# A change to a kernel

A Trainium2 kernel in raw Bass. Each change is traced through the code before it is run; then its result is given, and at the end why.

## The inputs

The reference program's inputs, by name, type and shape:

~~~text
L0_attn_x: float32 [4, 1024, 128]
L0_attn_time_decay: float32 [1, 1, 128]
L0_attn_time_first: float32 [1, 1, 128]
L0_attn_time_mix_k: float32 [1, 1, 128]
L0_attn_time_mix_v: float32 [1, 1, 128]
L0_attn_time_mix_r: float32 [1, 1, 128]
L0_attn_Wk: float32 [128, 128]
L0_attn_Wv: float32 [128, 128]
L0_attn_Wr: float32 [128, 128]
L0_attn_Wo: float32 [128, 128]
L0_ffn_w_gate: int32 [384, 128]
L0_ffn_w_up: int32 [384, 128]
L0_ffn_w_down: int32 [128, 384]
L1_attn_Wq: float32 [128, 128]
L1_attn_bq: float32 [128]
L1_attn_Wk: float32 [128, 128]
L1_attn_bk: float32 [128]
L1_attn_Wv: float32 [128, 128]
L1_attn_bv: float32 [128]
L1_attn_Wo: float32 [128, 128]
L1_attn_bo: float32 [128]
L1_ffn_ln_gamma: float32 [128]
L1_ffn_ln_beta: float32 [128]
L1_ffn_abel_w: float32 [128, 128]
L1_ffn_abel_b: float32 [128]
L1_ffn_moe_gate_w: float32 [128, 8]
L1_ffn_moe_gate_b: float32 [8]
L1_ffn_ew1: float32 [8, 128, 256]
L1_ffn_eb1: float32 [8, 256]
L1_ffn_ew2: float32 [8, 256, 128]
L1_ffn_eb2: float32 [8, 128]
L1_ffn_gens: float32 [3, 128, 128]
L1_ffn_gc_w: float32 [256, 1]
L1_ffn_gc_b: float32 [1]
~~~

## The kernel

This version passes the check below. Parts that the changes do not touch are left out, as marked.

~~~python
from contextlib import ExitStack
import concourse.bass as bass
from concourse import mybir
ALU = mybir.AluOpType
ACT = mybir.ActivationFunctionType
F32 = mybir.dt.float32
F16 = mybir.dt.float16
BF16 = mybir.dt.bfloat16
I32 = mybir.dt.int32
U32 = mybir.dt.uint32
AX = mybir.AxisListType
RMAX = bass.bass_isa.ReduceOp.max
P = 128
TILES = 4
# ... lines 15 to 17 left out
QSCALE = 1.0 / 127.0
WS = 64.0
# ... lines 20 to 27 left out
    before = [v for v in range(u) if MM1_BANK[v] == MM1_BANK[u]]
# ... lines 29 to 31 left out
def after(eng, sem, count):
    if isinstance(count, int) and count <= 0:
        return
    eng.wait_ge(sem, count)
# ... lines 36 to 39 left out
class Chain:
    def __init__(self, eng, sem, per_chunk=0):
        self.eng, self.sem, self.per_chunk = eng, sem, per_chunk
# ... lines 43 to 45 left out
    def link(self, instruction, wait=None):
        instruction.then_inc(self.sem, 1)
        self.n += 1
        if wait:
            wait(self.eng, self.sem, self.base + self.n)
        else:
            self.eng.wait_ge(self.sem, self.base + self.n)
    def close(self):
        assert self.n == self.per_chunk, (self.n, self.per_chunk)
def pipeline(eng, first, chunks, step, led=False):
    if not led:
        step(first - 1, 1, True, False, False)
    step(first, 0, True, True, False)
    with eng.Fori(0, (chunks - 2) // 2) as m:
        step(2 * m + (first + 1), 1, True, True, True)
        step(2 * m + (first + 2), 0, True, True, True)
    step(first + chunks - 1, 1, False, True, True)
    step(first + chunks, 0, False, False, True)
def deep_pipeline(eng, first, chunks, step):
    step(first - 2, 0, True, False, False, False)
    step(first - 1, 1, True, True, False, False)
    step(first, 0, True, True, True, False)
    with eng.Fori(0, (chunks - 4) // 2) as m:
        step(2 * m + (first + 1), 1, True, True, True, True)
        step(2 * m + (first + 2), 0, True, True, True, True)
    step(first + chunks - 3, 1, True, True, True, True)
    step(first + chunks - 2, 0, False, True, True, True)
    step(first + chunks - 1, 1, False, False, True, True)
    step(first + chunks, 0, False, False, False, True)
class Arena:
    def __init__(self, whole):
        self.whole, self.used = whole, 0
    def take(self, dims, dt=F32, parts=P):
# ... lines 79 to 82 left out
        view = self.whole[0:parts, self.used:self.used + words]
        self.used += words
        assert self.used <= self.whole.shape[1], self.used
# ... lines 86 to 92 left out
def macaron_kernel(nc, ins, out):
    B, T, C = ins["L0_attn_x"].shape
    TOK = B * T
    NCH = TOK // CH
    NT = TOK // P
    HB = ins["L0_ffn_w_gate"].shape[0] // P
    E, _, EH = ins["L1_ffn_ew1"].shape
    EB = EH // P
    NU = E * EB
# ... lines 102 to 104 left out
    with ctx:
# ... lines 106 to 108 left out
        def sem(name):
            return ctx.enter_context(nc.semaphore(name))
        psum = ctx.enter_context(nc.psum_tensor("bank", [P, 8 * CH], F32))
        bank = [psum[:, i * CH:(i + 1) * CH] for i in range(8)]
        X = sb("X", [P, NT * P])
# ... lines 114 to 116 left out
        spare = sb("spare", [P, 4])
# ... lines 118 to 123 left out
        rstd = sb("rstd", [P, NT])
# ... lines 125 to 127 left out
        rr = sb("rr", [P, NT])
        nbias2 = sb("nbias2", [P, NT])
        keep = sb("keep", [P, NT])
        shift = sb("shift", [P, NT])
# ... lines 132 to 137 left out
        abhi = sb("abhi", [P, P], F16)
        ablo = sb("ablo", [P, P], F16)
# ... lines 140 to 142 left out
        abel_b = sb("abel_b", [P, 1])
# ... lines 144 to 154 left out
        gc12 = sb("gc12", [P, 1])
# ... lines 156 to 171 left out
        Z = sb("Z", [P, 2, CH])
# ... lines 173 to 175 left out
        f0.xhi = a.take([2, CH], F16)
        f0.xlo = a.take([2, CH], F16)
# ... lines 178 to 199 left out
        tm.r0 = a.take([CH])
        tm.t = a.take([CH])
# ... lines 202 to 207 stand in the diff
        sm.wa = a.take([4, P])
        sm.ew1 = a.take([NU, P])
        sm.ew2 = a.take([NU, P])
        sm.ab = a.take([P])
# ... lines 212 to 215 left out
        sm.rr = a.take([NROT, 2 * P])
# ... lines 217 to 219 left out
        sm.blkT = a.take([NU // TILES, CH])
        sm.bias = a.take([CH], parts=3)
# ... lines 222 to 225 left out
        mo = Buffers()
        mo.xn = a.take([CH])
        mo.xhi = a.take([2, CH], F16)
        mo.xlo = a.take([2, CH], F16)
        mo.wB = a.take([2, E, CH])
        mo.hw = a.take([4, CH])
        mo.hhi = a.take([8, CH], F16)
        mo.hlo = a.take([8, CH], F16)
        mo.ab = a.take([2, CH])
        mo.dm = a.take([CH])
        mo.g0 = a.take([2, CH])
        mo.gs = a.take([CH])
        mo.r = a.take([CH])
        mo.lgs = a.take([TILES, E])
        mo.top = a.take([TILES, E])
        mo.topi = a.take([TILES, E], U32)
        mo.topf = a.take([TILES, E])
        mo.dtop = a.take([TILES])
        mo.th = a.take([TILES])
        mo.eq = a.take([2, TILES, E])
# ... lines 246 to 251 stand in the diff
        fl.xT = a.take([CH])
        fl.qk = a.take([2, 2 * CH])
# ... lines 254 to 315 left out
        S0.bias = S0.pool
        S0.bias_rows = sem("setup_bias_rows")
        S0.place = sem("setup_place")
        LN = Semaphores()
        LN.var = sem("norm_var")
        LN.dve = sem("norm_dve")
        LN.pool = sem("norm_pool")
        LN.rstd = sem("norm_rstd")
        LN.bn = sem("norm_bn")
        FF = Semaphores()
        FF.z = sem("ffn_z")
        FF.tr = sem("ffn_tr")
        FF.x = sem("ffn_x")
        FF.xhi = sem("ffn_xhi")
        FF.xlo = sem("ffn_xlo")
# ... lines 331 to 340 left out
        TM.tr = sem("mix_tr")
# ... lines 342 to 360 left out
        MO = Semaphores()
        MO.z = sem("moe_z")
        MO.tr = sem("moe_tr")
        MO.x = sem("moe_x")
        MO.own = sem("moe_own")
        MO.xhi = sem("moe_xhi")
        MO.xlo = sem("moe_xlo")
        MO.xn = sem("moe_xn")
        MO.logits = sem("moe_logits")
        MO.dtop = sem("moe_dtop")
        MO.th = sem("moe_th")
# ... lines 372 to 378 stand in the diff
        MO.gelu = sem("moe_gelu")
        MO.wd = sem("moe_wd")
        MO.wB = [sem(f"moe_wB{k}") for k in range(E // 2)]
        MO.hw = sem("moe_hw")
        MO.hhi = sem("moe_hhi")
        MO.hlo = sem("moe_hlo")
        MO.mm2 = sem("moe_mm2")
        MO.dm = sem("moe_dm")
        MO.gate = sem("moe_gate")
        MO.tg = sem("moe_tg")
        MO.zadd = sem("moe_zadd")
        MO.m = sem("moe_m")
        MO.g0 = sem("moe_g0")
        MO.gs = sem("moe_gs")
        MO.r = sem("moe_r")
        MO.rT = sem("moe_rT")
        FL = Semaphores()
        FL.z = sem("flow_z")
        FL.tr = sem("flow_tr")
# ... lines 398 to 441 left out
        CREDIT = 1
        def wait_apart(eng, sem, count, word=0):
            eng.wait_ge(sem, count)
            eng.memset(spare[:, word:word + 1], 0.0)
        def tile_of(c, t, number):
            return t * NCH + c if number in STRIDED else c * TILES + t
        def chunk_cols(view, chunks, number):
            if number in STRIDED:
                return view.rearrange("p (b n) -> p b n", b=TILES)[:, :, chunks]
            return view[:, chunks.start * TILES:chunks.stop * TILES]
        def stages(eng, ffn0, mixing, experts, flow, ahead):
            eng.wait_ge(S0.consts, N_CONST)
            eng.wait_ge(S0.x_first, 16)
            eng.wait_ge(S0.x_rest, 16 * (NCH - 1))
# ... lines 456 to 458 left out
            eng.wait_ge(FF.x, NCH + CREDIT)
            mixing(TM, 0, 2)
            ahead(FF, NCH, 3)
            eng.wait_ge(TM.x, NCH + CREDIT)
            ffn0(FF, NCH, 3)
            ahead(MO, 0, 4)
            eng.wait_ge(FF.x, 2 * NCH + CREDIT)
            eng.wait_ge(S0.flo, NU // TILES + 1)
# ... lines 467 to 473 stand in the diff
            experts(MO, NCH, 6)
        stored = ctx.enter_context(nc.semaphore("stored"))
        x_tiles = ins["L0_attn_x"].rearrange("b (t p) c -> p (b t) c", p=P)
        out_tiles = out.rearrange("b (t p) c -> p (b t) c", p=P)
        X3 = X[:, :].rearrange("p (t c) -> p t c", c=P)
        wrows = nc.dram_tensor("wrows", [2, E, CH], F32).ap()
        out_parts = out.rearrange("b (n p) c -> p b n c", p=P)
        X4 = X[:, :].rearrange("p (b n c) -> p b n c", b=TILES, c=P)
        block = ctx.enter_context(nc.Block())
        @block.sync
        def _(sp):
            sp.dma_start(sm.G, ins["L1_ffn_gens"].rearrange("r p c -> p r c")).then_inc(S0.w_gens, 16)
            for k, name in enumerate(("gate", "up")):
                sp.dma_start(sm.wi[:, k, :].rearrange("p (j d) -> p j d", d=P),
                             ins[f"L0_ffn_w_{name}"].rearrange("(j p) d -> p j d", p=P)).then_inc(S0.w_ffn0, 16)
            sp.dma_start(sm.wi[:, 2, :], ins["L0_ffn_w_down"]).then_inc(S0.w_ffn0, 16)
            sp.dma_start(X3[:, 0:TILES, :], x_tiles[:, 0:TILES, :]).then_inc(S0.x_first, 16)
            for k, name in enumerate(("Wk", "Wv", "Wr", "Wo")):
                sp.dma_start(sm.wa[:, k, :], ins[f"L0_attn_{name}"]).then_inc(S0.w_attn0, 16)
# ... lines 493 to 499 left out
            for half in (slice(0, NU // 2), slice(NU // 2, NU)):
                sp.dma_start(sm.ew2[:, half, :], ew2_rows[:, half, :]).then_inc(S0.w_ew2, 16)
# ... lines 502 to 515 left out
            for dst, src in moe_loads:
                sp.dma_start(dst, src).then_inc(S0.w_moe, 16)
            for k, name in enumerate(("Wq", "Wk", "Wv", "Wo")):
                sp.dma_start(fw[:, k, :], ins[f"L1_attn_{name}"]).then_inc(S0.w_flow, 16)
            for k, name in enumerate(("bq", "bk", "bv", "bo")):
                for r in range(3):
                    sp.dma_start(sm.bias[r:r + 1, k * P:(k + 1) * P],
                                 ins[f"L1_attn_{name}"].rearrange("(o c) -> o c", o=1)).then_inc(S0.w_flow, 16)
            def routes(c):
                sp.wait_ge(MO.wT, c + 1)
                for k in range(E // 2):
                    after(sp, MO.wB[k], 16 * c)
                sp.dma_start(wrows[c % 2], mo.wT[0:E, c % 2, :]).then_inc(MO.wd, 16)
                sp.wait_ge(MO.wd, 16 * (c + 1))
                after(sp, MO.hw, NU * (c - 1))
                for k in range(E // 2):
                    sp.dma_start(mo.wB[:, c % 2, 2 * k:2 * k + 2, :],
                                 wrows[c % 2, 2 * k:2 * k + 2, :].partition_broadcast(P)).then_inc(MO.wB[k], 16)
            for c in range(NCH):
                routes(c)
            routes(NCH)
# ... lines 537 to 543 stand in the diff
        def _(pool):
            def setup():
                pool.memset(ident[:, :], 0.0).then_inc(S0.pool, 1)
# ... lines 547 to 605 left out
            def rstd_part(S, number, n):
                def link(instruction):
                    norm_chain.link(instruction)
                chunks = (slice(0, 1), slice(1, NCH - 1), slice(NCH - 1, NCH))[n]
# ... lines 610 to 614 left out
                if S is MO:
                    link(pool.tensor_tensor(part(r2), part(rstd), part(rstd), ALU.mult))
# ... lines 617 to 619 left out
                    link(pool.tensor_tensor(part(rr), part(rstd), part(v2), ALU.mult))
                    link(pool.tensor_tensor(part(nbias2), part(nmean), part(rr), ALU.mult))
                    link(pool.tensor_scalar(part(keep), part(rstd), 0.5, 1.0, ALU.mult, ALU.add))
                    link(pool.tensor_scalar(part(shift), part(nbias), 0.5, None, ALU.mult))
                pool.memset(pool_spare[:, :], 0.0).then_inc(LN.rstd, 1)
# ... lines 625 to 631 left out
            def ahead(S, first, number):
                for n in range(1 if number == 1 else 0, 3):
                    pool.wait_ge(LN.var, 2 * number - (n < 2))
# ... lines 635 to 640 stand in the diff
                        for j in range(HB):
                            u = HB * p + j
                            pool.wait_ge(S.hhi, HB * i + j + 1)
                            pool.tensor_tensor(f0.hlo[:, u, :], f0.h[:, u % 2, :], f0.hhi[:, u, :],
                                               ALU.subtract).then_inc(S.hlo, 1)
                        if number == FOLD.stage and not lag:
                            low_fold((0, 1))
                        if number == FOLD.stage and not lead:
                            low_fold((2, 3))
                pipeline(pool, first, NCH, step, led=number == 1)
            def mixing(S, first, number):
                pool.wait_ge(S.init, 1)
                def step(i, p, far, lead, mid, lag):
                    o = p * CH
                    if mid:
                        e1 = tm.ex[:, 4 * p + 2, :]
                        pool.wait_ge(S.ex, 2 * i + 2)
                        pool.wait_ge(S.scans, 2 * i + 1)
                        pool.tensor_tensor(tm.n2, e1, tm.SB[:, o:o + CH], ALU.mult).then_inc(S.n12, 1)
                        pool.wait_ge(S.scans, 2 * i + 2)
                        pool.tensor_tensor(tm.n1, e1, tm.SA[:, o:o + CH], ALU.mult).then_inc(S.n12, 1)
                        pool.wait_ge(S.n12, 2 * i + 2)
                        pool.wait_ge(S.e2v, i + 1)
                        pool.tensor_tensor(tm.num, tm.n1, tm.e2v, ALU.add).then_inc(S.num, 1)
                        pool.wait_ge(S.num, 3 * i + 1)
                        pool.wait_ge(S.sr, i + 1)
                        pool.tensor_tensor(tm.ns, tm.num, tm.sr[:, p, :], ALU.mult).then_inc(S.num, 1)
                        pool.wait_ge(S.num, 3 * i + 2)
                        pool.wait_ge(S.dex, 2 * i + 2)
# ... lines 670 to 682 stand in the diff
            def flow(S, first, number):
                pool.wait_ge(S0.bias_rows, CH // (2 * P) + 2 * TILES)
# ... lines 685 to 723 left out
        def _(act):
            A = act.activation
            def setup():
                act.wait_ge(S0.gtp, 1)
                A(sm.GT.rearrange("p a b -> p (a b)"), bank[6][:, 0:NROT * P], ACT.Copy).then_inc(S0.gt, 1)
                for k in range(3):
                    act.wait_ge(S0.trf, k + 1)
                    A(f0hi[:, k, :], bank[k][:, 0:HB * P], ACT.Copy).then_inc(S0.f0hi, 1)
# ... lines 732 to 740 left out
                for r in range(NROT):
                    act.wait_ge(S0.gtp, r + 2)
                    A(sm.rr[:, r, P:2 * P], bank[5 + r][:, P:2 * P], ACT.Copy).then_inc(S0.gt, 1)
                act.wait_ge(FF.tr, 1)
                A(f0.xhi[:, 0, :], bank[0][:, :], ACT.Copy).then_inc(FF.xhi, 1)
                act.wait_ge(S0.w_moe, 16 * N_MOE)
                act.wait_ge(S0.folds, 1)
                A(ew1hi[:, :, :], sm.ew1, ACT.Identity, scale=gamma_s[:, 0:1]).then_inc(S0.e1hi, 1)
                A(abhi[:, :], sm.ab, ACT.Identity, scale=gamma_s[:, 0:1]).then_inc(S0.e1hi, 1)
            def fold_a():
                act.wait_ge(S0.small, 1)
                A(sm.eb2T, bank[FOLD.m][:, 0:E], ACT.Copy).then_inc(S0.eb2T, 1)
                for g in range(NU // TILES):
                    act.wait_ge(S0.ft, g + 1)
                    A(sm.blkT[:, g, :], bank[FOLD.turn[g]][:, :], ACT.Copy).then_inc(S0.fT, 1)
                    if g == 0:
                        act.wait_ge(S0.mtp, 1)
                        A(sm.MT, bank[FOLD.m][:, 0:P], ACT.Copy).then_inc(S0.mt, 1)
                    if g == 1:
                        act.wait_ge(S0.mtp, 2)
                        A(sm.R, bank[FOLD.m][:, 0:P], ACT.Copy).then_inc(S0.mt, 1)
            def fold_b():
                for g in range(NU // TILES):
# ... lines 764 to 766 left out
                    A(sm.blkT[:, g, :], bank[FOLD.out[g % 2]][:, :], ACT.Copy, scale=WS).then_inc(S0.fhi, 1)
                act.wait_ge(S0.fm, NU // TILES + 1)
                act.wait_ge(S0.consts, N_CONST)
                A(ebw[0:E, :], bank[FOLD.small][0:E, P:2 * P], ACT.Copy, scale=WS).then_inc(S0.fhi, 1)
            def normalise(c, zp, sem, first, number, tiles=range(TILES)):
                scale, bias = (rr, nbias2) if number in (4, 6) else (rstd, nbias)
                if tiles[0] == 0 and isinstance(c, int) and c < first + 2:
                    early = 0 if c > first else 1 if number == 5 else 2
                    act.wait_ge(LN.rstd, 3 * number - early)
                for t in tiles:
                    tile = tile_of(c - first, t, number)
                    last = A(Z[:, zp, t * P:(t + 1) * P], X[:, bass.ds(tile * P, P)], ACT.Identity,
                             bias=bias[:, bass.ds(tile, 1)], scale=scale[:, bass.ds(tile, 1)])
                if tiles[-1] == TILES - 1:
                    last.then_inc(sem, 1)
# ... lines 782 to 784 left out
            def ffn0(S, first, number):
                def step(i, p, lead, mid, lag):
                    def low(j):
                        act.wait_ge(S.h, HB * i + j + 1)
                        A(f0.hhi[:, HB * p + j, :], f0.h[:, (HB * p + j) % 2, :], ACT.Copy).then_inc(S.hhi, 1)
                    for j in range(HB):
                        if lead and mid and j == HB - 1:
                            act.wait_ge(S.tr, i + 2)
                            A(f0.xhi[:, 1 - p, :], bank[0][:, :], ACT.Copy).then_inc(S.xhi, 1)
                        if mid:
                            act.wait_ge(S.gu, HB * i + j + 1)
                            A(f0.sg[:, (HB * p + j) % 2, :], bank[1 + (HB * p + j) % 2][:, :], ACT.Silu,
                              scale=QSCALE).then_inc(S.sg, 1)
                        if lead and mid and j == 0:
                            normalise(i + 1, 1 - p, S.z, first, number)
                        if mid and j:
                            low(j - 1)
                        if lag and j == 1:
                            act.wait_ge(S.down_mm, i)
                            A(f0.y, bank[5][:, :], ACT.Copy).then_inc(S.y, 1)
                        if lead and not mid and j == HB - 1:
                            act.wait_ge(S.tr, i + 2)
                            A(f0.xhi[:, 1 - p, :], bank[0][:, :], ACT.Copy).then_inc(S.xhi, 1)
                    if mid:
                        low(HB - 1)
                pipeline(act, first, NCH, step, led=number == 1)
            def mixing(S, first, number):
                def step(i, p, far, lead, mid, lag):
                    n = 1 - p
                    def decays(m):
                        act.wait_ge(S.d, 2 * (i + 1) + m + 1)
                        for k, sign in enumerate((-1.0, 1.0) if m == 0 else (1.0, -1.0)):
                            A(tm.rl[:, 2 * m + k, :], tm.d[:, m, :], ACT.Relu, scale=sign).then_inc(S.rl, 1)
# ... lines 818 to 820 left out
                        A(tm.ex[:, 4 * n + 2 * m:4 * n + 2 * m + 2, :], tm.rl[:, 2 * m:2 * m + 2, :], ACT.Exp,
                          scale=-1.0).then_inc(S.ex, 1)
# ... lines 823 to 827 left out
                    if far:
                        act.wait_ge(S.tr, i + 3)
                        after(act, S.kv, 3 * (i + 2))
                        o = 1 + p * CH
                        A(tm.XN[:, o:o + CH], bank[0][:, :], ACT.Copy).then_inc(S.xn, 1)
# ... lines 833 to 836 left out
                    if mid:
# ... lines 838 to 840 left out
                        A(tm.r0, tm.lnd, ACT.Exp, scale=-1.0).then_inc(S.dex, 1)
                    if mid and not lead:
                        fold_b()
                    if lead:
                        if lag:
                            act.wait_ge(S.num, 3 * i - 1)
                        act.wait_ge(S.kv, 3 * (i + 1) + 2)
                        A(tm.sr[:, n, :], bank[3 + 3 * n][:, :], ACT.Sigmoid).then_inc(S.sr, 1)
                deep_pipeline(act, first, NCH, step)
            def experts(S, first, number):
                def step(i, p, lead, mid, lag):
                    def high(c, u):
                        act.wait_ge(S.hw, NU * c + u + 1)
                        after(act, S.mm2, NU * c + u - 7)
                        A(mo.hhi[:, u % 8, :], mo.hw[:, u % 4, :], ACT.Copy).then_inc(S.hhi, 1)
                    for u in range(NU):
                        if mid:
                            act.wait_ge(S.mm1, NU * i + u + 1)
                            A(bank[MM1_BANK[u]][:, :], bank[MM1_BANK[u]][:, :], ACT.Gelu, scale=1.0 / WS,
# ... lines 860 to 868 stand in the diff
                        if lag and u == 9:
                            act.wait_ge(S.gate, i)
                            A(bank[6][:, :], bank[6][:, :], ACT.Tanh, scale=0.5, bias=gcbh[:, :]).then_inc(S.tg, 1)
# ... lines 872 to 883 stand in the diff
            def flow(S, first, number):
                def turned_output(c):
                    act.wait_ge(S.oTp, c + 1)
                    after(act, S.out, c)
                    A(fl.oT, bank[4], ACT.Copy).then_inc(S.oT, 1)
                for i in range(-1, NCH + 1):
# ... lines 890 to 893 left out
                    if a < NCH:
                        act.wait_ge(S.tr, a + 1)
                        after(act, S.vp, a)
                        A(fl.xT, bank[1], ACT.Copy).then_inc(S.xT, 1)
                    if now:
                        act.wait_ge(S.pr2, b + 1)
                        A(fl.cum2, psum[:, 3 * CH:5 * CH], ACT.Copy).then_inc(S.snap2, 1)
                        act.preload_act_table_set("natural_log_exp_and_others")
                        act.wait_ge(S.con, b + 1)
                        A(fl.cs, fl.con[:, TILES * HEADS:2 * TILES * HEADS], ACT.Exp, scale=place_inv[:, b:b + 1])\
# ... lines 904 to 915 left out
                    if a < NCH:
# ... lines 917 to 919 left out
                        A(fl.v[:, a % 3, :], bank[0], ACT.Copy).then_inc(S.v, 1)
                    if now:
                        act.wait_ge(S.rc, b + 1)
                        A(fl.cum3, bank[3][:, 0:TILES * HEADS], ACT.Copy).then_inc(S.snap3, 1)
                    if a + 1 < NCH:
                        normalise(a + 1, (a + 1) % 2, S.z, first, number)
                    if a < NCH:
                        act.wait_ge(S.pr, a + 1)
                        A(fl.cum1, psum[:, CH:3 * CH], ACT.Copy).then_inc(S.snap1, 1)
                    if now:
                        act.wait_ge(S.qqTp, b + 1)
                        after(act, S.oTp, b - 1)
                        A(fl.qqT[:, b % 2, :], bank[3], ACT.Copy).then_inc(S.qqT, 1)
# ... lines 933 to 936 left out
        def _(dve):
            TS, TT, STT = dve.tensor_scalar, dve.tensor_tensor, dve.scalar_tensor_tensor
            flat = "p a b -> p (a b)"
            halves = "p (a b) -> p a b"
            def setup():
                dve.wait_ge(S0.w_gens, 16)
                TS(sm.G, sm.G, 0.5 ** SQUARINGS, None, ALU.mult).then_inc(S0.g, 1)
# ... lines 944 to 950 left out
                TS(rest[:, :], tvec[:, 2:5], -1.0, 1.0, ALU.mult, ALU.add).then_inc(S0.rest, 1)
# ... lines 952 to 954 left out
                for n, k in enumerate(range(TAYLOR - 1, 0, -1)):
                    for r in range(NROT):
# ... lines 957 to 960 left out
                        else:
                            dve.tensor_copy(sm.rr[:, r, 0:P], bank[5 + r][:, 0:P]).then_inc(S0.rot, 1)
# ... lines 963 to 972 left out
                for i in range(SQUARINGS):
# ... lines 974 to 981 left out
                    if i == SQUARINGS - 3:
                        dve.wait_ge(S0.w_moe, 16 * N_MOE)
                        TS(gamma_s[:, :], gamma[:, :], WS, None, ALU.mult).then_inc(S0.folds, 1)
# ... lines 985 to 987 left out
                dve.wait_ge(FF.xhi, 1)
                TT(f0.xlo[:, 0, :], bank[0][:, :], f0.xhi[:, 0, :], ALU.subtract).then_inc(FF.xlo, 1)
# ... lines 990 to 1017 left out
            def variances(number, last):
                chunks = slice(NCH - 1, NCH) if last else slice(1 if number == 1 else 0, NCH - 1)
                dve.wait_ge(LN.bn, NCH * number - 1 - (not last))
                variance_of(chunks, number if number == 6 else 0, LN.var)
            def variance_of(chunks, number, sem):
# ... lines 1023 to 1026 left out
                TT(m, col(1), col(4), ALU.subtract).then_inc(LN.dve, 1)
                TT(v, col(2), col(5), ALU.add).then_inc(LN.dve, 1)
                norm_chain.n += 2
                link(STT(out=nm, in0=col(1), scalar=-1.0, in1=col(4), op0=ALU.mult, op1=ALU.subtract))
                TS(nm, nm, 0.5, None, ALU.mult).then_inc(LN.dve, 1)
# ... lines 1032 to 1043 left out
            def finish_x(c, first, in0, scalar, sem, count):
                add_to_x(c, first, in0, scalar, sem)
                wait_apart(dve, sem, count)
                tile_stats(c - first)
            def ffn0(S, first, number):
                if first == 0:
                    dve.memset(spare[:, 1:2], 0.0).then_inc(S.x, CREDIT)
                def step(i, p, lead, mid, lag):
                    if lag and not mid:
                        variances(number + 1, False)
                    if mid:
                        for j in range(HB):
                            if lead and j == HB - 1:
                                dve.wait_ge(S.xhi, i + 2)
                                TT(f0.xlo[:, 1 - p, :], bank[0][:, :], f0.xhi[:, 1 - p, :], ALU.subtract)\
                                    .then_inc(S.xlo, 1)
                            u = (HB * p + j) % 2
                            dve.wait_ge(S.sg, HB * i + j + 1)
                            after(dve, S.hlo, HB * i + j - 1)
                            STT(out=f0.h[:, u, :], in0=bank[3 + u][:, :], scalar=QSCALE, in1=f0.sg[:, u, :],
                                op0=ALU.mult, op1=ALU.mult).then_inc(S.h, 1)
                    if mid and not lag and number == FOLD.stage:
                        fold_a()
                    if lead and not mid:
                        dve.wait_ge(S.xhi, i + 2)
                        TT(f0.xlo[:, 1 - p, :], bank[0][:, :], f0.xhi[:, 1 - p, :], ALU.subtract)\
                            .then_inc(S.xlo, 1)
                    if lag:
                        dve.wait_ge(S.down, i)
                        finish_x(i - 1, first, bank[7][:, :], 0.5 * QSCALE, S.x, i + CREDIT)
                pipeline(dve, first, NCH, step, led=number == 1)
            def mixing(S, first, number):
# ... lines 1076 to 1081 left out
                dve.memset(spare[:, 1:2], 0.0).then_inc(S.x, CREDIT)
                def step(i, p, far, lead, mid, lag):
# ... lines 1084 to 1121 left out
                    if lag:
                        dve.wait_ge(S.out, i)
                        finish_x(i - 1, first, bank[7][:, :], -1.0, S.x, i + CREDIT)
# ... lines 1125 to 1131 stand in the diff
                    n = 1 - p
# ... lines 1133 to 1138 stand in the diff
                            dve.wait_ge(S.gelu, NU * i + u + 1)
                            if u % (2 * EB) == 0:
                                dve.wait_ge(S.wB[u // (2 * EB)], 16 * i + 16)
                            after(dve, S.hlo, NU * i + u - 3)
                            TT(mo.hw[:, u % 4, :], bank[MM1_BANK[u]][:, :], mo.wB[:, p, u // EB, :], ALU.mult)\
                                .then_inc(S.hw, 1)
                        if lag and u == 4:
                            dve.wait_ge(S.dm, i)
                            dve.wait_ge(S.g0, i)
                            STT(out=mo.gs, in0=mo.dm, scalar=gcw[:, 1:2], in1=mo.g0[:, n, :], op0=ALU.mult,
                                op1=ALU.add).then_inc(S.gs, 1)
# ... lines 1150 to 1164 stand in the diff
                                op1=ALU.mult).then_inc(S.m, 1)
                            dve.wait_ge(S.m, i)
                            STT(out=mo.r, in0=bank[6][:, :], scalar=0.5, in1=mo.ab[:, n, :], op0=ALU.mult,
                                op1=ALU.add).then_inc(S.r, 1)
                        if lead and u == 5:
                            own.at(i + 1)
                            dve.wait_ge(S.logits, i + 2)
                            own.link(TT(mo.lgs, bank[7][:, 0:TILES * E].rearrange("p (t e) -> p t e", e=E),
                                        gate_b4[:, :, :], ALU.add), wait_apart)
                            for t in range(TILES):
# ... lines 1175 to 1177 left out
                               ALU.subtract).then_inc(S.dtop, 1)
                            for t in range(TILES):
# ... lines 1180 to 1185 stand in the diff
                            own.link(TT(mo.sum, mo.eq[:, 0, :, :], mo.eq[:, 1, :, :], ALU.add))
                            own.link(TT(mo.diff, mo.eq[:, 0, :, :], mo.eq[:, 1, :, :], ALU.subtract))
                        if lead and u == 8:
                            dve.wait_ge(S.th, i + 2)
                            share = mo.th.rearrange("p (t o) -> p t o", o=1).to_broadcast([P, TILES, E])
                            own.link(TT(mo.wd, mo.diff, share, ALU.mult))
                            own.close()
                            TT(mo.wd, mo.wd, mo.sum, ALU.add).then_inc(S.wpair, 1)
                        if lag and u == 13:
# ... lines 1195 to 1201 stand in the diff
                            dve.wait_ge(S.wpT, i + 2)
                            after(dve, S.wd, 16 * i)
                            dve.tensor_copy(mo.wT[0:E, n, :], bank[7][0:E, :]).then_inc(S.wT, 1)
                pipeline(dve, first, NCH, step)
            def flow(S, first, number):
                G = TILES * HEADS
                def turn(c, b):
# ... lines 1209 to 1219 left out
                    dve.tensor_reduce(fl.o1[:, c % 2, b * P:(b + 1) * P],
                                      fl.prod[:, b % 2, :].rearrange("p (x d) -> p x d", d=HD), AX.X, ALU.add)\
# ... lines 1222 to 1233 left out
                for i in range(-1, NCH + 1):
# ... lines 1235 to 1266 left out
                    if a < NCH:
# ... lines 1268 to 1274 left out
                        TS(fl.rn, fl.r1, place[:, a:a + 1], None, ALU.mult).then_inc(S.rn, 1)
# ... lines 1276 to 1281 left out
        def _(pe):
            mm, tr = pe.matmul, pe.transpose
            def three(dst, whi, wlo, xhi, xlo, start=True, stop=True):
                mm(dst, whi, xhi, start=start, stop=False, skip_group_check=True)
                mm(dst, whi, xlo, start=False, stop=False, skip_group_check=True)
                return mm(dst, wlo, xhi, start=False, stop=stop, skip_group_check=True)
            def setup():
# ... lines 1289 to 1308 left out
                for r in range(NROT):
                    pe.wait_ge(S0.rot, NROT * (TAYLOR - 1) + r + 1)
                    tr(bank[5 + r][:, P:2 * P], rot(r), ident[:, :]).then_inc(S0.gtp, 1)
# ... lines 1312 to 1361 left out
            def ffn0(S, first, number):
                def step(i, p, lead, mid, lag):
                    for j in range(HB):
                        if mid:
                            if j == 0:
                                pe.wait_ge(S.xlo, i + 1)
                            b = (HB * p + j) % 2
                            after(pe, S.h, HB * i + j - 1)
                            cols = slice(j * P, (j + 1) * P)
                            for k, dst in ((0, bank[1 + b]), (1, bank[3 + b])):
                                last = three(dst[:, :], f0hi[:, k, cols], f0lo[:, k, cols], f0.xhi[:, p, :],
                                             f0.xlo[:, p, :])
                            last.then_inc(S.gu, 1)
                        if lag and j == 1:
                            pe.wait_ge(S.hlo, HB * i)
                            for m in range(HB):
                                u = HB * (1 - p) + m
                                w = slice(m * P, (m + 1) * P)
                                last = three(bank[5][:, :], f0hi[:, 2, w], f0lo[:, 2, w], f0.hhi[:, u, :],
                                             f0.hlo[:, u, :], start=(m == 0), stop=(m == HB - 1))
                            last.then_inc(S.down_mm, 1)
                        if lead and j == 1:
                            turn_chunk(Z, 1 - p, S.z, i + 2, S.tr)
                    if lag:
                        pe.wait_ge(S.y, i)
                        after(pe, S.x, i - 1 + CREDIT)
                        for t in range(TILES):
                            tok = slice(t * P, (t + 1) * P)
                            last = tr(bank[7][:, tok], f0.y[:, tok], ident[:, :])
                        last.then_inc(S.down, 1)
# ... lines 1392 to 1394 left out
                def step(i, p, far, lead, mid, lag):
                    if mid and not lead:
                        pe.wait_ge(S.xn, NCH)
                        pe.wait_ge(S.d, 2 * NCH)
                        pe.wait_ge(S.sr, NCH)
                        pe.wait_ge(S.e2v, NCH - 1)
                        fold_a()
                    if far:
                        turn_chunk(Z, p, S.z, i + 3, S.tr)
                    if lag:
                        pe.wait_ge(S.y, i)
                        after(pe, S.x, i - 1 + CREDIT)
                        for t in range(TILES):
                            tok = slice(t * P, (t + 1) * P)
                            last = mm(bank[7][:, tok], tm.y[:, 1 - p, tok], woT[:, :], start=True, stop=True)
                        last.then_inc(S.out, 1)
                    if mid and not lead:
                        fold_b()
                    if far:
                        o = p * CH
                        pe.wait_ge(S.xn, i + 3)
                        for m in (0, 2, 1):
                            if mid and m == 0:
                                pe.wait_ge(S.d, 2 * (i + 1))
                            if mid and m == 2:
                                pe.wait_ge(S.sr, i + 1)
                            if mid and m == 1:
                                pe.wait_ge(S.e2v, i + 1)
                            to = bank[1 + 3 * p + m][:, :]
                            mm(to, wnow[:, m, :], tm.XN[:, o + 1:o + 1 + CH], start=True, stop=False)
                            mm(to, wlast[:, m, :], tm.XN[:, o:o + CH], start=False, stop=True).then_inc(S.kv, 1)
                deep_pipeline(pe, first, NCH, step)
            def experts(S, first, number):
                TAIL = {0: (10,), 1: (11, 12), 2: (13, 14), 3: (15,)}
                def step(i, p, lead, mid, lag):
                    n = 1 - p
                    def second(c, cp, u):
                        pe.wait_ge(S.hlo, NU * c + u + 1)
                        if u == 0:
                            after(pe, S.dm, c)
                            mm(bank[5][:, :], ebw[:, :], mo.wT[:, cp, :], start=True, stop=False,
                               skip_group_check=True)
                        three(bank[5][:, :], ew2hi[:, u, :], ew2lo[:, u, :], mo.hhi[:, u % 8, :],
                              mo.hlo[:, u % 8, :], start=False, stop=(u == NU - 1)).then_inc(S.mm2, 1)
                    for u in range(NU):
                        if mid:
                            if u == 0:
                                pe.wait_ge(S.xlo, i + 1)
                            after(pe, S.hw, NU * i + bank_free(u))
                            three(bank[MM1_BANK[u]][:, :], ew1hi[:, u, :], ew1lo[:, u, :], mo.xhi[:, p, :],
                                  mo.xlo[:, p, :]).then_inc(S.mm1, 1)
                        for v in TAIL.get(u, ()) if lag else ():
# ... lines 1447 to 1462 stand in the diff
                            last.then_inc(S.logits, 1)
                        if lag and u == 12:
                            pe.wait_ge(S.r, i)
                            for t in range(TILES):
                                tok = slice(t * P, (t + 1) * P)
                                last = tr(bank[6][:, tok], mo.r[:, tok], ident[:, :])
                            last.then_inc(S.rT, 1)
                        if lead and u == 10:
                            pe.wait_ge(S.wpair, i + 2)
# ... lines 1472 to 1482 stand in the diff
                pe.wait_ge(S0.bias_rows, CH // (2 * P) + 2 * TILES)
                pe.wait_ge(S.init, 2)
# ... lines 1485 to 1610 left out
~~~

## The check

Each version is built for the chip and then run in the instruction-level simulator with its race detector on. The run must end, and the outputs must be finite and agree with the reference within bounds. A version can fail by a data race, a semaphore race, a deadlock, NaN or inf, wrong values, a read of memory that it has not written, or a refusal by the build. The simulator fills memory that was never written with NaN and refuses most reads of bytes that still belong to an earlier tile.

## Change 1, to the kernel above

~~~diff
--- before.py
+++ after.py
@@ -202,6 +202,7 @@
         tm.y0 = a.take([CH])
         tm.sr = a.take([2, CH])
         tm.y = a.take([2, CH])
+        TM_WORDS = a.used
         sm = Buffers()
         sm.wi = a.take([3, HB * P], I32)
         sm.wf = a.take([3, HB * P])
@@ -246,6 +247,7 @@
         mo.sum = a.take([TILES, E])
         mo.diff = a.take([TILES, E])
         mo.wd = a.take([TILES, E])
+        a.used = max(a.used, TM_WORDS)
         mo.wT = a.take([2, CH])
         a = Arena(arena)
         fl = Buffers()
@@ -372,7 +374,6 @@
         MO.wpair = sem("moe_wpair")
         MO.wpT = sem("moe_wpT")
         MO.wT = sem("moe_wT")
-        MO.zero = sem("moe_zero")
         MO.abel_mm = sem("moe_abel_mm")
         MO.abel = sem("moe_abel")
         MO.mm1 = sem("moe_mm1")
@@ -467,7 +468,7 @@
             eng.wait_ge(S0.fhi, NU // TILES + 1)
             experts(MO, 0, 4)
             ahead(FL, 0, 5)
-            eng.wait_ge(MO.x, NCH)
+            eng.wait_ge(MO.x, NCH + CREDIT)
             flow(FL, 0, 5)
             ahead(MO, NCH, 6)
             eng.wait_ge(FL.x, NCH)
@@ -537,7 +538,7 @@
             for c in range(NCH):
                 if c + 1 < NCH:
                     routes(NCH + c + 1)
-                sp.wait_ge(MO.x, c + (NCH + 1))
+                sp.wait_ge(MO.x, c + (NCH + 1 + CREDIT))
                 sp.dma_start(out_parts[:, :, c:c + 1, :], X4[:, :, c:c + 1, :]).then_inc(stored, 16)
             sp.wait_ge(stored, 16 * NCH)
         @block.gpsimd
@@ -635,6 +636,7 @@
                     rstd_part(S, number, n)
                 if number == 2:
                     bias_parts()
+                    pool.memset(mo.wT, 0.0)
             def ffn0(S, first, number):
                 def step(i, p, lead, mid, lag):
                     if mid:
@@ -670,13 +672,22 @@
                         pool.tensor_tensor(tm.y0, tm.ns, tm.r0, ALU.mult).then_inc(S.num, 1)
                 deep_pipeline(pool, first, NCH, step)
             def experts(S, first, number):
-                pool.memset(mo.wT, 0.0).then_inc(S.zero, 1)
                 def step(i, p, lead, mid, lag):
                     def low(u):
                         pool.wait_ge(S.hhi, NU * i + u + 1)
                         pool.tensor_tensor(mo.hlo[:, u % 8, :], mo.hw[:, u % 4, :], mo.hhi[:, u % 8, :],
                                            ALU.subtract).then_inc(S.hlo, 1)
                     for u in range(NU):
+                        if lead and mid and u == 0:
+                            after(pool, S.tr, i)
+                            if isinstance(i, int) and i == first:
+                                pool.wait_ge(LN.rstd, 3 * number)
+                            for t in range(TILES):
+                                tile = tile_of(i + 1 - first, t, number)
+                                last = pool.tensor_scalar(Z[:, 1 - p, t * P:(t + 1) * P], X[:, bass.ds(tile * P, P)],
+                                                          rr[:, bass.ds(tile, 1)], nbias2[:, bass.ds(tile, 1)],
+                                                          ALU.mult, ALU.add)
+                            last.then_inc(S.z, 1)
                         if mid:
                             low(u)
                 pipeline(pool, first, NCH, step)
@@ -860,9 +871,7 @@
                               bias=eb1[:, u:u + 1]).then_inc(S.gelu, 1)
                             if u:
                                 high(i, u - 1)
-                        if lead and mid and u < TILES // 2:
-                            normalise(i + 1, 1 - p, S.z, first, number, [2 * u, 2 * u + 1])
-                        if lead and u == 4:
+                        if lead and u == 3:
                             act.wait_ge(S.tr, i + 2)
                             A(mo.xn, bank[6][:, :], ACT.Copy).then_inc(S.xn, 1)
                             A(mo.xhi[:, 1 - p, :], bank[6][:, :], ACT.Copy).then_inc(S.xhi, 1)
@@ -872,12 +881,13 @@
                         if lead and u == 7:
                             act.wait_ge(S.dtop, i + 2)
                             A(mo.th, mo.dtop, ACT.Tanh, scale=0.5).then_inc(S.th, 1)
-                        if lead and u == NU - 1:
-                            act.wait_ge(S.abel_mm, i + 2)
-                            A(mo.ab[:, 1 - p, :], bank[6][:, :], ACT.Gelu, scale=1.0 / WS, bias=abel_b[:, :])\
+                        if mid and u == 13:
+                            act.wait_ge(S.abel_mm, i + 1)
+                            A(mo.ab[:, p, :], bank[7][:, :], ACT.Gelu, scale=1.0 / WS, bias=abel_b[:, :])\
                                 .then_inc(S.abel, 1)
-                            act.wait_ge(S.abel, i + 2)
-                            A(mo.g0[:, 1 - p, :], mo.ab[:, 1 - p, :], ACT.Copy, scale=gc12[:, :]).then_inc(S.g0, 1)
+                        if mid and u == 14:
+                            act.wait_ge(S.abel, i + 1)
+                            A(mo.g0[:, p, :], mo.ab[:, p, :], ACT.Copy, scale=gc12[:, :]).then_inc(S.g0, 1)
                     if mid:
                         high(i, NU - 1)
                 pipeline(act, first, NCH, step)
@@ -1125,7 +1135,9 @@
                 deep_pipeline(dve, first, NCH, step)
             def experts(S, first, number):
                 own = Chain(dve, S.own, 9)
-                dve.wait_ge(S.zero, 1 if first == 0 else 2)
+                if first == 0:
+                    dve.memset(spare[:, 1:2], 0.0).then_inc(S.x, CREDIT)
+                ZADD = (9, 11, 12, 14)
                 def step(i, p, lead, mid, lag):
                     if lag and not mid and number < 6:
                         variances(number + 1, False)
@@ -1133,6 +1145,7 @@
                     for u in range(NU):
                         if lag and u == 3:
                             dve.wait_ge(S.mm2, NU * i)
+                            dve.wait_ge(S.abel, i)
                             STT(out=mo.dm, in0=bank[5][:, :], scalar=0.5 / WS, in1=mo.ab[:, n, :],
                                 op0=ALU.mult, op1=ALU.subtract).then_inc(S.dm, 1)
                         if mid:
@@ -1150,15 +1163,16 @@
                         if lead and u == 4:
                             dve.wait_ge(S.xhi, i + 2)
                             TT(mo.xlo[:, n, :], bank[6][:, :], mo.xhi[:, n, :], ALU.subtract).then_inc(S.xlo, 1)
-                        if lead and u == 12:
-                            dve.wait_ge(S.z, i + 2)
-                            if isinstance(i, int) and i < first + 1:
-                                dve.wait_ge(LN.rstd, 3 * number - (2 if i + 1 == first else 0))
-                            for t in range(TILES):
-                                k = tile_of(i + 1 - first, t, number)
-                                tile, c = X[:, bass.ds(k * P, P)], bass.ds(k, 1)
-                                last = TS(tile, tile, keep[:, c], shift[:, c], ALU.mult, ALU.add)
-                            last.then_inc(S.zadd, 1)
+                        if lead and u in ZADD:
+                            if u == ZADD[0]:
+                                dve.wait_ge(S.z, i + 2)
+                                if isinstance(i, int) and i < first + 1:
+                                    dve.wait_ge(LN.rstd, 3 * number - (2 if i + 1 == first else 0))
+                            k = tile_of(i + 1 - first, ZADD.index(u), number)
+                            tile, c = X[:, bass.ds(k * P, P)], bass.ds(k, 1)
+                            last = TS(tile, tile, keep[:, c], shift[:, c], ALU.mult, ALU.add)
+                            if u == ZADD[-1]:
+                                last.then_inc(S.zadd, 1)
                         if lag and u == 10:
                             dve.wait_ge(S.tg, i)
                             STT(out=bank[6][:, :], in0=bank[6][:, :], scalar=1.0, in1=mo.dm, op0=ALU.add,
@@ -1180,6 +1194,7 @@
                                 last = dve.max_index(mo.topi[:, t, :], mo.top[:, t, :], mo.lgs[:, t, :])
                             own.link(last)
                             own.link(dve.tensor_copy(mo.topf, mo.topi))
+                        if lead and u == 6:
                             for m in range(2):
                                 own.link(TT(mo.eq[:, m, :, :], iota8[:, :, :],
                                             mo.topf[:, :, m:m + 1].to_broadcast([P, TILES, E]), ALU.is_equal))
@@ -1195,7 +1210,7 @@
                             dve.wait_ge(S.rT, i)
                             dve.wait_ge(S.zadd, i)
                             if first == 0:
-                                finish_x(i - 1, first, bank[6][:, :], 0.5, S.x, i)
+                                finish_x(i - 1, first, bank[6][:, :], 0.5, S.x, i + CREDIT)
                             else:
                                 add_to_x(i - 1, first, bank[6][:, :], 0.5, S.x, number)
                         if lead and u == 11:
@@ -1447,16 +1462,17 @@
                             second(i - 1, n, v)
                         if mid and u >= SKEW:
                             second(i, p, u - SKEW)
-                        if lead and u == 3:
-                            after(pe, S.abel, i + 1)
+                        if lead and u == 2:
+                            after(pe, S.x, i)
                             turn_chunk(Z, n, S.z, i + 2, S.tr, 6)
                         if lag and u == 8:
                             pe.wait_ge(S.gs, i)
                             if lead:
                                 pe.wait_ge(S.xlo, i + 2)
                             mm(bank[6][:, :], ones128[:, :], mo.gs, start=True, stop=True).then_inc(S.gate, 1)
-                        if lead and u == 5:
+                        if lead and u == 4:
                             pe.wait_ge(S.xn, i + 2)
+                            after(pe, S.abel, i)
                             for t in range(TILES):
                                 last = mm(bank[7][:, t * E:(t + 1) * E], mo.xn[:, t * P:(t + 1) * P], gate_g[:, :],
                                           start=True, stop=True)
@@ -1472,11 +1488,10 @@
                             for t in range(TILES):
                                 last = tr(bank[7][0:E, t * P:(t + 1) * P], mo.wd[:, t, :], ident[:, :])
                             last.then_inc(S.wpT, 1)
-                        if lead and u == NU - 1:
-                            if lag:
-                                pe.wait_ge(S.x, i)
-                            pe.wait_ge(S.xlo, i + 2)
-                            three(bank[6][:, :], abhi[:, :], ablo[:, :], mo.xhi[:, n, :], mo.xlo[:, n, :])\
+                        if mid and u == 12:
+                            if lead:
+                                pe.wait_ge(S.wT, i + 2)
+                            three(bank[7][:, :], abhi[:, :], ablo[:, :], mo.xhi[:, p, :], mo.xlo[:, p, :])\
                                 .then_inc(S.abel_mm, 1)
                 pipeline(pe, first, NCH, step)
             def flow(S, first, number):
~~~

### Trace

1. The hunks in order.
- `TM_WORDS = a.used` after `tm.y`; then `a.used = max(a.used, TM_WORDS)` before `mo.wT`: the two wT slots lie past tm.
- `MO.zero` is removed.
- `stages`: the wait on `MO.x` becomes `NCH + CREDIT`; the sync store waits gain CREDIT.
- Pool `ahead`: `pool.memset(mo.wT, 0.0)` once, at number 2.
- Pool `experts`: the memset goes; at `lead and mid and u == 0` Pool normalises chunk i+1 into Z and increments `S.z`.
- ACT: its in-loop `normalise` goes; the xn/xhi copies move to u=3; abel moves to bank 7, chunk i, u=13, and g0 to u=14.
- DVE: the zero wait goes, a CREDIT memset is added, `S.abel` is waited on before dm, zadd is spread over u=9, 11, 12, 14, and eq moves to u=6.
- PE: turn at u=2 under `S.x`, logits at u=4 under `S.abel`, abel matmul at u=12 into bank 7.

2. Space and aliasing of wT. With CH=512 and E=8, the mo buffers before wT are 1536 + 8192 + 6144 + 1024 + 512 + 1024 + 512 + 512 words plus about 296, near 19752. `sm` follows tm in the same arena, so wT lies over some sm words, or over the first of them if TM_WORDS is larger. In that latter case this is `sm.wi`, used up in setup before ffn0 stage 1, and Pool reaches number 2 only behind `LN.var`, that is, after stage 1 outputs. tm's full list is left out, so the other case cannot be formed. Does flow overwrite wT? The fl list is also left out. Rows 0:E are rewritten per chunk by `dve.tensor_copy(mo.wT[0:E, n, :], ...)`. Not settled by printed lines, but no fault shown.

3. Is the wT memset ordered before DVE writes and PE reads? It carries no increment, but later Pool instructions in mixing and ffn0 increment `num` and `hlo`, and the FF.x chain reaches DVE long before experts. The Trainium skill gives Pool as FIFO per core, and each later instruction completes on all cores. Closed by those increments.

4. Credit on `MO.x`. DVE adds 1 when `first == 0`, then 1 per chunk. At step i, chunk i-2 finished makes `(i-1)+1 = i`. PE's `after(pe, S.x, i)` before the bank 6 turn is therefore exactly the release of chunk i-2's `rT` in bank 6. At i=2 the wait is 2: credit plus chunk 0. In the second call at i=NCH+2 it is NCH+2: credit, NCH chunks, and chunk NCH. The end of the first call is NCH+1, matching `NCH + CREDIT`; store c waits c+NCH+2. All increments are DVE's. Closed.

5. Bank 6 inside a step: turn u=2, ACT copies u=3, DVE xlo u=4, gate matmul u=8 behind `S.xlo` i+2, Tanh u=9, DVE u=10, rT u=12, finish u=13. No overlap.

6. Bank 7: logits at u=4 wait `S.abel` i (chunk i-1 read), lgs u=5, wpT u=10, wT copy u=11, abel at u=12 behind `S.wT` i+2 when lead. In the last mid step lead is false; is ACT's read of chunk i-1 done? ACT's u=13 of step i-1 precedes its gelu(i,0), and PE at u=12 has already waited through hw/hlo counts of chunk i in `second(i, p, u - SKEW)` or `bank_free`. SKEW's value is not printed, but DVE's dm at u=3 also waits `S.abel` i before its later hw products. Closed as far as the lines show.

7. Double buffers. `mo.xhi[:, p]` is read at step i u=12 and rewritten by ACT at step i+1 u=3 behind `S.tr`, whose PE transposes follow the abel matmul on PE. `mo.ab[:, p]` of chunk i-2 is last read for `mo.r` in step i-1; ACT rewrites at step i u=13 after Tanh at u=9, which waits gate i, from gs i, from DVE's u=4 of step i. Closed.

8. Deadlock. PE u=12 waits wT from DVE u=11, which needs wpT from PE u=10; ACT u=13 needs PE u=12; DVE u=3 needs abel from the previous step. Pool u=0 waits `S.tr` i, which PE gave in step i-1. No cycle appears.

9. zadd: DVE's first part at u=9 waits `S.z` i+2, so X is overwritten only after it was normalised. `finish_x` at u=13 waits `S.zadd` i, already reached two chunks back. Pool's `tensor_scalar` has SBUF operands and two fp32 [P,1] scalars, no PSUM. Legal.

10. Who increments `S.z` now? The pool block is under `lead and mid`, so it covers chunks first+1 onward. Step `first - 1` has lead only, so chunk first still comes from outside the loop; the removed ACT block had the same `lead and mid` condition. `normalise` is an ACT function with `early = 0 if c > first else ... 2`, so ACT's `ahead` (its body is in left-out lines) is where chunk first is made, with `last.then_inc(sem, 1)`. `MO.z` then has two incrementing engines: ACT takes it to 1, Pool to 2 and on.

11. Does anything put ACT's increment before Pool's first? First call, i=0, p=0: `after(pool, S.tr, i)` has count 0 and returns at once. The next wait is `LN.rstd` 12, which Pool itself raises. Pool's step -1 contains nothing. Before it, `stages` has Pool wait for `FF.x`, `S0.flo` and `S0.fhi`. `FF.x` comes from DVE, whose last chunk depends on ACT's f0.y of ffn0, which precedes ACT's `ahead(MO, 0, 4)` in program order. `S0.fhi` comes from ACT's fold_b during mixing, earlier still. None follows ACT's normalise of chunk 0.

12. Could `LN.rstd` supply the order? ACT's chunk 0 waits for 12 - 2 = 10; Pool goes on to 11 and 12 from `LN.var` 7 and 8 without hearing from ACT. So ACT may still be at chunk 0 while Pool writes Z[:,1] and increments.

13. The consequence: PE at i=-1 waits `S.z` >= 1 before transposing Z[:,0]. Pool's increment for chunk 1 can satisfy it. In time ACT probably goes first, since var 8 lags var 7 by the last chunk's finish, but no semaphore says so. The data slot itself is right: Z[:,1] was freed by earlier transposes. It is the count that is ambiguous.

14. Second call, i=NCH: `S.tr` >= NCH is met by the first call's transposes; chunk NCH would make NCH+1. PE's wait of NCH+1 on `S.z` can again be met by Pool instead of ACT. From i=first+1 on, `S.tr` >= i includes chunk first and the order holds.

15. Weighing: the arithmetic of credits, banks 6 and 7 and the double buffers closes. The aliasing of wT stays partly unseen. The unclosed place is `MO.z`, fed by ACT and Pool with no order at each call's first trip; the same gap would let PE read Z early, but the semaphore is met first. The forecast is a semaphore race, with some doubt because ACT's `ahead` is not printed.

Verdict before the run: it fails with a semaphore race (chance of passing: 24 in 100).

### Result

The version failed with a semaphore race.

~~~text
SemaphoreRace: Pool (I-762) increments semaphore 179:moe_z from 1 to 2 and is not ordered after PE (I-7852)'s wait for it >= 1, which can be met by Activation (I-2579) (incremented it to 1) and also by this update: on hardware the wait may pass after either.
~~~

## Trying a fix

Steps 11 to 14 found this: Activation's increment of moe_z to 1 and Pool's from 1 to 2 have no order, so PE's wait for >= 1 is ambiguous. Pool must wait for `first + 1` at each call's first normalise, before its own increment.

~~~diff
--- before.py
+++ after.py
@@ -682,4 +682,5 @@
                             after(pool, S.tr, i)
                             if isinstance(i, int) and i == first:
+                                pool.wait_ge(S.z, first + 1)
                                 pool.wait_ge(LN.rstd, 3 * number)
                             for t in range(TILES):
~~~

Pool's increment to `first + 2` now follows Activation's to `first + 1`, the one that PE and DVE count, in both calls. Activation's chunk needs only `LN.rstd` 10 or 16, which Pool raises earlier in `ahead`, so no cycle arises. Later increments are all Pool's. No space or count changes. The remaining risk is a fault hidden behind this one, chiefly `mo.wT` lying over `sm` buffers still used by the folds. Chance of passing: 77 in 100.

The patched version passed the check.

The run confirms the added `pool.wait_ge(S.z, first + 1)`: Activation's increment precedes Pool's at both calls' first trips; the patched version was not run on a chip. It cures the fault and keeps the change whole. Pool's first normalise loses its overlap with Activation's chunk; the wait could stand before the last tile's `tensor_scalar`. "Later increments are all Pool's" holds within one call; Activation raises `S.z` again to `NCH + 1`.

## Why change 1 failed

For a wait for at least a count, an increment that it did not count is safe when ordered after the wait, or after the increments that the wait counted. That rule is settled from the tools' source. Before the change, `normalise` under `lead and mid` kept both chunks on Activation.

The fault is real on a chip: if Pool comes first, PE can transpose `Z[:,0]` before Activation has written it. The Trainium skill's page on the architecture says that the engines run in parallel and synchronise only through semaphores.

The trace in hindsight. The forecast was right. Steps 10 to 12 decided it.

Step 8 is false in "which PE gave in step i-1". The turn in step i waits for `S.z` at i+2, and Activation waits for `S.tr` at i+2 in that step, so the count i comes from step i-2. Its finding of no cycle is unaffected.

Step 9's reason, that the wait on `S.z` i+2 protects X, does not hold at the first trip of the failing version, where Pool's increment can meet the count 1. Its conclusion stands, because DVE at u=4 has already waited for `S.xhi`, which Activation raises after chunk 0. In the patched version the reason holds too.

Steps 2, 6 and 10 leaned on left-out lines (the fl list, `SKEW`, `ahead`). The message confirms that Activation makes the first increment. The patched version keeps the wT placement and the memset at number 2, so its pass shows that the check finds no fault in them. The failing run stopped short of step 14's second call; the patched version completed it with the wait in place.

To carry over. When work that increments a counting semaphore moves to another engine while an earlier increment stays behind, check at the first trip that the new increment is ordered after the consumer's wait for the old one, or after the old increment itself; a wait with count 0 orders nothing.
